# A change to a kernel

A Trainium2 kernel in raw Bass. Each change is traced through the code before it is run; then its result is given, and at the end why.

## The inputs

From the reference program:

~~~python
kernel_name = 'mk_gps_d1_gnn_r8_d5b3b2'
~~~

The reference program's inputs, by name, type and shape:

~~~text
x: float32 [1250, 512]
src: int32 [21250]
dst: int32 [21250]
L0_gnn_W1: float32 [512, 512]
L0_gnn_b1: float32 [512]
L0_gnn_W2: float32 [512, 512]
L0_gnn_b2: float32 [512]
L0_mix_w: float32 [256, 512]
L0_mix_Wkqv: float32 [512, 1536]
L0_mix_bkqv: float32 [1536]
L0_mix_Wo: float32 [512, 512]
L0_mix_bo: float32 [512]
L0_mix_W1: float32 [512, 512]
L0_mix_b1: float32 [512]
L0_mix_W2: float32 [512, 512]
L0_mix_b2: float32 [512]
L0_mix_g1: float32 [512]
L0_mix_be1: float32 [512]
L0_mix_g2: float32 [512]
L0_mix_be2: float32 [512]
L0_ffn_router_w: float32 [512, 8]
L0_ffn_router_b: float32 [8]
L0_ffn_gate_up_proj: float32 [8, 512, 2048]
L0_ffn_gate_up_proj_bias: float32 [8, 2048]
L0_ffn_down_proj: float32 [8, 1024, 512]
L0_ffn_down_proj_bias: float32 [8, 512]
~~~

## The kernel

This version passes the check below. Parts that the changes do not touch are left out, as marked.

~~~python
from contextlib import ExitStack
import concourse.bass as bass
from concourse import mybir
ALU = mybir.AluOpType
ACT = mybir.ActivationFunctionType
AX_X = mybir.AxisListType.X
F32 = mybir.dt.float32
F32R = mybir.dt.float32r
BF16 = mybir.dt.bfloat16
I32 = mybir.dt.int32
U32 = mybir.dt.uint32
I16 = mybir.dt.int16
P = 128
BANK = 512
EPS = 1e-5
ATT_EPS = 1e-8
def bass_gps_gnn_performer_moe(nc, x, src, dst, gw1, gb1, gw2, gb2, w, wkqv, bkqv, wo, bo, w1, b1, w2, b2,
                               g1, be1, g2, be2, rw, rb, wgu, bgu, wd, bd, out):
    N, D = x.shape
    E = src.shape[0]
    M = w.shape[0]
    NX = rw.shape[1]
    I = wd.shape[1]
    TOP = 2
    NT = -(-N // P)
    KD = D // P
    KM = M // P
    KI = I // P
    LAST = N - (NT - 1) * P
    ET = -(-E // P)
    EFULL = E // P
    EREST = E - EFULL * P
    LONG_SHIFT = 5
    assert (P << LONG_SHIFT) <= 1 << 12
    NOWHERE = 2047
    SLOTS = (TOP * N + NX * (P - 1)) // P
    SLOTS_MIN = -(-TOP * N // P)
    RING = 4
    assert D == BANK and EREST and ET + RING - 1 <= 2 * P and M % P == 0
    def rows(t):
        return P if t < NT - 1 else LAST
    COLS = [(a, min(BANK, N - a)) for a in range(0, N, BANK)]
    NC = len(COLS)
    TPC = BANK // P
    a_n = 0
    def a_stage(n):
        nonlocal a_n
        a_n += n
        return a_n - n
    A_VEC = a_stage(1)
    A_WT = a_stage(KM)
    A_Z = a_stage(KD * NC)
    A_XMT = a_stage(KD * NC)
    A_KQ = a_stage(2 * KD * NC)
    A_KP = a_stage(NT)
    A_QP = a_stage(NT)
    A_QPT = a_stage(KM * NC)
    A_R = a_stage(KD * NC)
    A_KPTV = a_stage(KM)
    A_ATT = a_stage(KD * NC)
    A_H = a_stage(KD * NC)
    A_G = a_stage(KD * NC)
    A_X2T = a_stage(NT)
    A_END = a_n
    D_EDGE, D_RANGE, D_XDK, D_V = 0, 1, 2, 3
    D_XDQ = D_V + NT
    D_KSUM = D_XDQ + 1
    D_Y = D_KSUM + 1
# ... lines 69 to 77 left out
    D_RANK = d_last
    D_SLOT = D_RANK + 1
    with ExitStack() as ctx:
        def sb(name, shape, dt=F32):
            return ctx.enter_context(nc.sbuf_tensor(name, shape, dt))
        def sem(name):
            return ctx.enter_context(nc.semaphore(name))
# ... lines 85 to 87 left out
        HALF = 2 * KD * N + NT * M
        assert NT * N <= HALF
        XL = -(-NT * N // 8) * 8
# ... lines 91 to 93 left out
        arena = sb("arena", [P, B5 + NT * D])
        CW = KD * BANK
        GC, DC = 2 * I // BANK, KI // KD
# ... lines 97 to 102 left out
        def t3(ap, n):
            return ap.rearrange("p (a b) -> p a b", a=n)
# ... lines 105 to 109 left out
        f_sp = nc.alloc_sbuf_tensor_at("features_split", [P, 2, KD, N], F32R, offset=arena_at)
# ... lines 111 to 123 left out
        f_whole = t3(arena[:, B2:B2 + KD * N], KD)
        zero = arena[:, B2:B2 + D]
        gT = f_whole
        zT = t3(arena[:, B4:B4 + KD * N], KD)
        rT = zT
        sq_k, sq_q = (t3(arena[:, o:o + 2 * N], 2) for o in (2 * KD * N, B2 + NT * M))
        RW = NT * P + P
# ... lines 131 to 140 left out
        WSZ = KD * D
# ... lines 142 to 144 left out
        EW = N + (NT - 1) * P
# ... lines 146 to 158 left out
        BIAS_STEP = WSZ + KD * M
# ... lines 160 to 171 left out
        V_G1, V_BE1, V_G2, V_BE2, V_GB1, V_B1, V_BK, V_BQ = (KD * i for i in range(8))
# ... lines 173 to 208 left out
        def r1_take(n):
            nonlocal o
            o += n
            assert o <= NT * D
            return r1[:, o - n:o]
# ... lines 214 to 216 left out
        KT = TOP * NT
# ... lines 218 to 245 left out
        CB = 4
        yg = arena[:, 0:CB * TOP * D].rearrange("p (b k c) -> p b k c", b=CB, k=TOP)
        ob = t3(arena[:, CB * TOP * D:CB * (TOP + 1) * D], CB)
        ps = ctx.enter_context(nc.psum_tensor("ps", [P, 8, BANK], F32))
        x2_d = nc.dram_tensor("x2_scratch", (N, D), F32, kind="Internal").ap()
        y_d = nc.dram_tensor("y_scratch", (SLOTS * P, D), F32, kind="Internal").ap()
# ... lines 252 to 258 left out
        a_in, a_out = sem("act_tile_full"), sem("act_tile_out")
        d_in, d_out = sem("dve_tile_full"), sem("dve_tile_out")
        range_ready = sem("edge_ranges_ready")
        oh_ready, oh_free = sem("onehots_ready"), sem("onehots_free")
        c_full, c_out = sem("counts_full"), sem("counts_out")
        ct_full, ct_out = sem("countsT_full"), sem("countsT_out")
        sq_ready, ks_ready = sem("squares_ready"), sem("keys_sum_ready")
        nmr_ready, xn_ready = sem("nmr_ready"), sem("xn_ready")
        xh_ready, xl_ready = sem("xn_leading_ready"), sem("xn_rest_ready")
        sl_hi, sl_ready = sem("slice_leading"), sem("slice_ready")
        wv_hi, wv_ready = sem("wv_leading"), sem("wv_ready")
        f_mid, f_hi, f_ready = (sem(n) for n in ("features_unsplit", "features_leading", "features_ready"))
        xm_ready, yh_ready = sem("xm_ready"), sem("yhat_ready")
        xy_ready = sem("x_plus_y_ready")
        xn2_ready = sem("xn2_ready")
        st_x2 = [sem(f"x2_stored{i}") for i in range(2)]
        y_ready = sem("y_rows_ready")
        msk_ready, slot_ready, route_ready, exp_in, exp_out = (sem(n) for n in (
            "mask_ready", "slot_onehots_ready", "route_ready", "gate_exp_in", "gate_exp_out"))
        zero_ready, st_zero = sem("zeros_ready"), sem("zeros_stored")
        gu_raw = [sem(f"gate_up_chunk_loaded{i}") for i in range(2)]
# ... lines 280 to 294 left out
        SLICES = [(wt, col0 + b * P, n0 + b * NC)
                  for wt, col0, n0 in ((kqv_s, 0, A_KQ), (kqv_s, D, A_KQ + KD * NC), (gw1_s, 0, A_R), (w1_s, 0, A_G))
                  for b in range(KD)]
        S_K, S_Q, S_R, S_G = (i * KD for i in range(4))
        def slice_of(n):
            return slices[n // S_G][:, n % 2]
        def whole_slice(n):
            wt, col, n0 = SLICES[n]
            return wt[:, :, col:col + P]
        def tiled(ap):
            return ap.rearrange("(k p) n -> p k n", p=P)
        def one_row(ap):
            return ap.rearrange("(a n) -> a n", a=1)
        @block.sync
        def _(sp):
# ... lines 310 to 332 left out
            for to, f in ((wo_s, wo), (w1_s, w1), (w2_s, w2)):
                sp.dma_start(to, tiled(f)).then_inc(ld_ow1w2, 16)
            sp.wait_ge(a_in, A_R + KD * NC)
            sp.dma_start(gw2_s, tiled(gw2)).then_inc(ld_gw2, 16)
            def load_gate_up(e, c):
                w_e = wgu[bass.ds(e, 1), :, c * BANK:(c + 1) * BANK] if not isinstance(e, int) else \
                    wgu[e:e + 1, :, c * BANK:(c + 1) * BANK]
                sp.dma_start(t3(raw_gu[c % 2], KD), w_e.rearrange("a (k p) n -> p (a k) n", p=P))\
                    .then_inc(gu_raw[c % 2], 16)
            def load_down(e, h):
                w_e = wd[bass.ds(e, 1), h * CW // KD:(h + 1) * CW // KD, :] if not isinstance(e, int) else \
                    wd[e:e + 1, h * CW // KD:(h + 1) * CW // KD, :]
                sp.dma_start(t3(raw_d[h], KD), w_e.rearrange("a (k p) n -> p (a k) n", p=P)).then_inc(d_raw[h], 16)
# ... lines 346 to 348 left out
            load_gate_up(0, 1)
            sp.wait_ge(a_in, A_G + KD * NC)
            load_down(0, 0)
            for t in range(NT):
# ... lines 353 to 394 left out
        def _(pool):
            n_link = 0
            def link(ins):
                nonlocal n_link
                n_link += 1
                ins.then_inc(pch, 1)
                pool.wait_ge(pch, n_link)
            link(nc.gpsimd.memset(ident[:, :], 0.0))
            nc.gpsimd.affine_select(out=ident[:, :], in_=ident[:, :], compare_op=ALU.not_equal, fill=1.0, base=0,
# ... lines 404 to 411 left out
            nc.gpsimd.iota(iota16[:, :], pattern=[[1, NT * P]], base=0, channel_multiplier=0,
                           allow_small_or_imprecise_dtypes=True).then_inc(consts, 1)
            nc.gpsimd.iota(erow[:, 4, 0:ET], pattern=[[1, ET]], base=0, channel_multiplier=0,
                           allow_small_or_imprecise_dtypes=True).then_inc(consts, 1)
            link(nc.gpsimd.memset(e_id[:, :], 0.0))
            nc.gpsimd.affine_select(out=e_id[:, (NT - 1) * P:NT * P], in_=e_id[:, (NT - 1) * P:NT * P],
# ... lines 418 to 420 left out
            nc.gpsimd.affine_select(out=tri_b[:, :], in_=ones_b[:, :], compare_op=ALU.is_gt, fill=0.0, base=0,
                                    pattern=[[1, P]], channel_multiplier=-1).then_inc(consts, 1)
            pool.wait_ge(st_zero, 16 * (SLOTS - SLOTS_MIN))
            for t in range(NT):
                r = rows(t)
                pool.wait_ge(xh_ready, t + 1)
                nc.gpsimd.tensor_tensor(xl[0:r, t, :], xn[0:r, t, :], xh[0:r, t, :].bitcast(F32), ALU.subtract)\
                    .then_inc(xl_ready, 1)
            def slice_rest(*ns):
                for n in ns:
                    pool.wait_ge(sl_hi, n + 1)
                    nc.gpsimd.tensor_tensor(slice_of(n)[:, 1], whole_slice(n), slice_of(n)[:, 0].bitcast(F32),
                                            ALU.subtract).then_inc(sl_ready, 1)
            def features_rest(n0):
                for b in range(KD):
                    for c, (a, m) in enumerate(COLS):
                        pool.wait_ge(f_hi, n0 + b * NC + c + 1)
                        nc.gpsimd.tensor_tensor(f_sp[:, 1, b, a:a + m], f_whole[:, b, a:a + m],
                                                f_sp[:, 0, b, a:a + m].bitcast(F32), ALU.subtract).then_inc(f_ready, 1)
            slice_rest(0, 1)
            features_rest(0)
            slice_rest(*range(2, S_R + 2))
            for k in range(KD):
                pool.wait_ge(wv_hi, k + 1)
                nc.gpsimd.tensor_tensor(wv_sp[:, k, D:2 * D], kqv_s[:, k, 2 * D:3 * D], wv_sp[:, k, 0:D].bitcast(F32),
                                        ALU.subtract).then_inc(wv_ready, 1)
            for b in range(KD):
                pool.wait_ge(f_hi, KD * NC + b + 1)
                nc.gpsimd.tensor_tensor(f_sp[:, 1, b, :], zT[:, b, :], f_sp[:, 0, b, :].bitcast(F32), ALU.subtract)\
                    .then_inc(f_ready, 1)
            slice_rest(S_R + 2, S_R + 3)
            pool.wait_ge(ld_rows, 6 * 16)
            link(nc.gpsimd.tensor_tensor(b2_b[:, :], b2_b[:, :], gb2_b[:, :], ALU.add))
            slice_rest(S_G, S_G + 1)
            for t in range(NT):
                pool.wait_ge(y_ready, t + 1)
                r = rows(t)
                link(nc.gpsimd.tensor_tensor(xr[0:r, t, :], xr[0:r, t, :], v[0:r, t, :], ALU.add))
                nc.gpsimd.tensor_tensor(xr[0:r, t, :], xr[0:r, t, :], b2_b[0:r, :], ALU.add).then_inc(xy_ready, 1)
            features_rest(KD * NC + KD)
            slice_rest(S_G + 2, S_G + 3)
            pool.wait_ge(xy_ready, NT)
            nc.gpsimd.iota(iota1[:, :], pattern=[[1, NX]], base=1, channel_multiplier=0,
                           allow_small_or_imprecise_dtypes=True).then_inc(consts, 1)
            nc.gpsimd.iota(iota_s[:, :], pattern=[[1, SLOTS]], base=0, channel_multiplier=0,
                           allow_small_or_imprecise_dtypes=True).then_inc(consts, 1)
            nc.gpsimd.iota(t3(tile_no, TOP), pattern=[[0, TOP], [1, NT]], base=0, channel_multiplier=0,
                           allow_small_or_imprecise_dtypes=True).then_inc(consts, 1)
            nc.gpsimd.iota(iota_c[:, :], pattern=[[1, P]], base=0, channel_multiplier=0,
                           allow_small_or_imprecise_dtypes=True).then_inc(consts, 1)
            pool.sem_inc(gu_split, 1)
            pool.sem_inc(d_split, DC)
            for c in range(GC):
                pool.wait_ge(gu_hi, c + 1)
                nc.gpsimd.tensor_tensor(w_sp[:, c, 1, :], raw_gu[c % 2], w_sp[:, c, 0, :].bitcast(F32), ALU.subtract)\
                    .then_inc(gu_split, 1)
            for h in range(DC):
                pool.wait_ge(d_hi, h + 1)
                nc.gpsimd.tensor_tensor(w_sp[:, GC + h, 1, :], raw_d[h], w_sp[:, GC + h, 0, :].bitcast(F32),
                                        ALU.subtract).then_inc(d_split, 1)
            pool.wait_ge(route_ready, 1)
            for i in range(2):
                pool.wait_ge(st_x2[i], 16 * (NT // 2))
            last = nc.gpsimd.value_load(last_i[0:1, 1:2], min_val=SLOTS_MIN - 1, max_val=SLOTS - 1)
            pool.sem_inc(xt_full, 1)
            with pool.Fori(0, last + 1) as s:
                pool.wait_ge(xt_full, s + 1)
                nc.gpsimd.tensor_copy(idx_s[:, :], idx_i[:, bass.ds(s, 1)]).then_inc(idx_ready, 1)
                pool.wait_ge(idx_ready, s + 1)
                pool.sem_inc(pool_passed, 1)
                nc.gpsimd.indirect_dma_start(xs, None, x2_d, bass.IndirectOffsetOnAxis(ap=idx_s[:, :], axis=0),
                                             bounds_check=N - 1).then_inc(gath, 16)
                pool.wait_ge(gath, (s + 1) * 16)
            pool.wait_ge(y_st, nc.gpsimd.snap((last + 3) * 16))
            pool.sem_inc(pool_passed, 1)
            for t in range(NT):
                r = rows(t)
                if t >= CB:
                    pool.wait_ge(o_ready, t - CB + 1)
                for k in range(TOP):
                    nc.gpsimd.indirect_dma_start(yg[0:r, t % CB, k, :], None, y_d,
# ... lines 502 to 504 left out
        def _(act):
            n_sqrt = 0
            def sqrt(a, b):
                nonlocal n_sqrt
                n_sqrt += 1
                act.wait_ge(sq_in, n_sqrt)
                nc.scalar.activation(sd[:, a:b], ve[:, a:b], ACT.Sqrt).then_inc(sq_out, 1)
            def full(n):
                act.wait_ge(a_in, n + 1)
                return ps[:, n % 4, :]
            def slice_hi(n):
                if n in (S_K, S_R, S_G):
                    act.wait_ge(*{S_K: (ld_kqv, 16), S_R: (ld_gw1, 16), S_G: (ld_ow1w2, 3 * 16)}[n])
                if n % S_G >= 2:
                    act.wait_ge(a_in, SLICES[n - 2][2] + NC)
                nc.scalar.copy(slice_of(n)[:, 0], whole_slice(n)).then_inc(sl_hi, 1)
            def features_hi(n0):
                for b in range(KD):
                    for c, (a, m) in enumerate(COLS):
                        act.wait_ge(f_mid, n0 + b * NC + c + 1)
                        nc.scalar.copy(f_sp[:, 0, b, a:a + m], f_whole[:, b, a:a + m]).then_inc(f_hi, 1)
            def linear(to, n0, cols, fn, bias, n_slice, n_last):
                for b in range(KD):
                    if b and n_slice + b + 1 <= n_last:
                        slice_hi(n_slice + b + 1)
                    for c, (a, m) in enumerate(cols):
                        bank = full(n0 + b * NC + c)
                        nc.scalar.activation(to[:, b, a:a + m], bank[:, 0:m], fn,
                                             bias=vT[:, bias + b:bias + b + 1]).then_inc(a_out, 1)
            nc.scalar.copy(vT[:, :], full(A_VEC)[:, 0:8 * KD]).then_inc(a_out, 1)
            for m in range(KM):
# ... lines 536 to 544 left out
            for j in range(NT + 1):
# ... lines 546 to 551 left out
                if j == 0:
                    sqrt(0, NT)
                    sqrt(0, NT)
                    for t in range(NT):
# ... lines 556 to 558 left out
                        nc.scalar.activation(xn[0:r, t, :], xr[0:r, t, :], ACT.Identity, scale=rstd[0:r, t:t + 1],
                                             bias=nmr[0:r, t:t + 1]).then_inc(xn_ready, 1)
                    for t in range(NT):
                        act.wait_ge(xn_ready, t + 1)
                        nc.scalar.copy(xh[0:rows(t), t, :], xn[0:rows(t), t, :]).then_inc(xh_ready, 1)
                if j == 1:
                    act.wait_ge(nmr_ready, 2)
                    for t in range(NT):
                        r = rows(t)
                        act.wait_ge(xl_ready, t + 1)
                        nc.scalar.activation(xm[0:r, t, :], xn[0:r, t, :], ACT.Copy,
                                             scale=rstd2[0:r, t:t + 1]).then_inc(xm_ready, 1)
                if j < NT:
                    for g in range(NC):
# ... lines 573 to 577 left out
                        def turned(to):
                            nc.scalar.copy(to[:, TPC * g:TPC * g + whole, j * P:j * P + r], bank[:, 0:whole, 0:r])\
                                .then_inc(ct_out, 1)
                            if whole < TPC:
                                nc.scalar.copy(to[0:LAST, NT - 1, j * P:j * P + r], bank[0:LAST, whole, 0:r])\
                                    .then_inc(ct_out, 1)
# ... lines 584 to 590 left out
            for b in range(KD):
                for c, (a, m) in enumerate(COLS):
                    nc.scalar.copy(zT[:, b, a:a + m], full(A_Z + b * NC + c)[:, 0:m]).then_inc(a_out, 1)
            features_hi(0)
            linear(kT, A_KQ, COLS, ACT.Identity, V_BK, S_K, S_Q)
            slice_hi(S_Q + 1)
            linear(qT, A_KQ + KD * NC, COLS, ACT.Identity, V_BQ, S_Q, S_R)
            slice_hi(S_R + 1)
            act.wait_ge(sl_ready, S_R)
            for k in range(KD):
                nc.scalar.copy(wv_sp[:, k, 0:D], kqv_s[:, k, 2 * D:3 * D]).then_inc(wv_hi, 1)
            for i, (to, n0, d0) in enumerate(((kp, A_KP, D_XDK), (qp, A_QP, D_XDQ))):
                if i:
                    act.wait_ge(d_in, D_V + NT)
                    for b in range(KD):
                        nc.scalar.copy(f_sp[:, 0, b, :], zT[:, b, :]).then_inc(f_hi, 1)
                act.wait_ge(d_out, d0 + 1)
                for t in range(NT):
# ... lines 609 to 626 left out
            def gate_up_hi(i, c):
                act.wait_ge(gu_raw[c % 2], i * 32 + 16 * (c // 2 + 1))
                nc.scalar.copy(w_sp[:, c, 0, :], raw_gu[c % 2]).then_inc(gu_hi, 1)
            def down_hi(i, h):
                act.wait_ge(d_raw[h], i * 16 + 16)
                nc.scalar.copy(w_sp[:, GC + h, 0, :], raw_d[h]).then_inc(d_hi, 1)
# ... lines 633 to 652 left out
            def xsT_out(s):
                act.wait_ge(xt_full, s + 2)
                if not (isinstance(s, int) and s == 0):
                    act.wait_ge(gu_full, s * GC)
                nc.scalar.copy(xT_sp[:, 0, :], ps[:, 7, :]).then_inc(xt_hi, 1)
# ... lines 658 to 679 left out
            def change_down(s):
                changed = nc.scalar.value_load(change_i[0:1, bass.ds(s - 1, 1)], min_val=0, max_val=1)
                i = nc.scalar.snap(nc.scalar.value_load(place_i[0:1, bass.ds(s, 1)], min_val=0, max_val=NX - 1))
                with act.If(changed):
                    act.wait_ge(dn_full, s)
                    for h in range(DC):
                        down_hi(i, h)
            def aT_out(n):
                for h in range(2):
                    act.wait_ge(at_full, 2 * n + h)
                    nc.scalar.copy(aT_sp[:, 0, h * BANK:(h + 1) * BANK], ps[:, 4 + h, :]).then_inc(at_hi, 1)
            def store(n):
                act.wait_ge(slot_done, n + 1)
                act.wait_ge(y_st, 16 * (n + 1))
                act.dma_start(y_d[bass.ds((n - 1) * P, P), :], ybuf[:, (n - 1) % 2, :]).then_inc(y_st, 16)
# ... lines 695 to 711 left out
        def _(dve):
            n_link = 0
            def link(ins):
                nonlocal n_link
                n_link += 1
                ins.then_inc(dch, 1)
                dve.wait_ge(dch, n_link)
            def full(n):
                dve.wait_ge(d_in, n + 1)
                return ps[:, 4 + n % 4, :]
            n_sqrt = 0
            def stats(t, rows_of):
                r = rows(t)
                link(nc.vector.bn_stats(st6[0:r, t, :], rows_of[0:r, t, :]))
                link(nc.vector.bn_aggr(mv[0:r, t, :], st6[0:r, t, :]))
            def rstds(a, b):
                nonlocal n_sqrt
                n_sqrt += 1
                nc.vector.tensor_scalar(ve[:, a:b], mv[:, a:b, 1], EPS, None, ALU.add).then_inc(sq_in, 1)
                dve.wait_ge(sq_out, n_sqrt)
                link(nc.vector.reciprocal(rstd[:, a:b], sd[:, a:b]))
            def normed(to, rows_of, t):
                r = rows(t)
                return nc.vector.tensor_scalar(to, rows_of[0:r, t, :], mv[0:r, t, 0:1], rstd[0:r, t:t + 1],
                                               ALU.subtract, ALU.mult)
# ... lines 737 to 796 left out
                    nc.vector.scalar_tensor_tensor(out=nmr[:, :], in0=mv[:, :, 0], scalar=-1.0, in1=rstd[:, :],
                                                   op0=ALU.mult, op1=ALU.mult).then_inc(nmr_ready, 1)
                    n_sqrt += 1
                    link(nc.vector.tensor_tensor(ve[:, :], mv[:, :, 1], rstd[:, :], ALU.mult))
                    link(nc.vector.tensor_tensor(ve[:, :], ve[:, :], rstd[:, :], ALU.mult))
                    nc.vector.tensor_scalar(ve[:, :], ve[:, :], EPS, None, ALU.add).then_inc(sq_in, 1)
                if j == 1:
                    dve.wait_ge(sq_out, n_sqrt)
                    nc.vector.reciprocal(rstd2[:, :], sd[:, :]).then_inc(nmr_ready, 1)
            def features(n0, n, scale, bias):
                for b in range(KD):
                    for c, (a, m) in enumerate(COLS):
                        i = b * NC + c
                        dve.wait_ge(a_in, n0 + i + 1)
                        nc.vector.tensor_scalar(f_whole[:, b, a:a + m], ps[:, (n0 + i) % 4, 0:m],
                                                vT[:, scale + b:scale + b + 1], vT[:, bias + b:bias + b + 1],
                                                ALU.mult, ALU.add).then_inc(f_mid, 1)
            dve.wait_ge(a_out, A_XMT)
            features(A_XMT, 0, V_G1, V_BE1)
            dve.wait_ge(a_out, A_KQ + KD * NC)
            def squares(xT, sq):
                for b in range(KD):
                    ins = nc.vector.tensor_tensor(sq[:, min(b, 1), :], xT[:, b, :], xT[:, b, :], ALU.mult)
                    link(ins)
                    if b:
                        ins = nc.vector.tensor_tensor(sq[:, 0, :], sq[:, 0, :], sq[:, 1, :], ALU.add)
                        link(ins)
                dve.sem_inc(sq_ready, 1)
            squares(kT, sq_k)
            nc.vector.tensor_scalar(xdn[:, 0:NT], full(D_XDK)[:, 0:NT], -0.5, None, ALU.mult).then_inc(d_out, 1)
            dve.wait_ge(a_out, A_KQ + 2 * KD * NC)
            dve.wait_ge(a_in, A_KP + NT)
            squares(qT, sq_q)
            dve.wait_ge(ld_rows, 6 * 16)
            for t in range(NT):
                r = rows(t)
                nc.vector.tensor_tensor(v[0:r, t, :], full(D_V + t)[0:r, :], bv_b[0:r, :], ALU.add).then_inc(d_out, 1)
            nc.vector.tensor_scalar(xdn[:, NT:2 * NT], full(D_XDQ)[:, 0:NT], -0.5, None, ALU.mult).then_inc(d_out, 1)
            dve.wait_ge(a_out, A_R + KD * NC)
            for t in range(1, NT):
                r = rows(t)
                link(nc.vector.tensor_tensor(kpsum[0:r, :], kp[0:r, 0, :] if t == 1 else kpsum[0:r, :], kp[0:r, t, :],
                                             ALU.add))
            dve.sem_inc(ks_ready, 1)
            nc.vector.tensor_copy(ksum, full(D_KSUM)[:, 0:M]).then_inc(d_out, 1)
            dve.wait_ge(d_out, D_KSUM + 1)
            link(nc.vector.memset(den[:, :], 1.0))
            dve.wait_ge(a_out, A_QP + NT)
# ... lines 845 to 855 left out
                dve.sem_inc(d_out, 1)
                nc.vector.tensor_tensor(v[0:r, t, :], v[0:r, t, :], bo_b[0:r, :], ALU.add).then_inc(y_ready, 1)
                dve.wait_ge(y_ready, t + 1)
                stats(t, v)
                if t % TPC == TPC - 1 or t == NT - 1:
                    a = t - t % TPC
                    rstds(a, t + 1)
                    for u in range(a, t + 1):
                        normed(yhat[0:rows(u), u, :], v, u).then_inc(yh_ready, 1)
            features(A_H, KD * NC, V_G2, V_BE2)
            link(nc.vector.memset(logit[:, :, :], 0.0))
            for t in range(NT + 2):
                if t < NT:
                    r = rows(t)
                    bank = full(D_X1[t])
                    dve.wait_ge(xy_ready, t + 1)
                    nc.vector.tensor_tensor(xr[0:r, t, :], bank[0:r, :], xr[0:r, t, :], ALU.add).then_inc(d_out, 1)
                    dve.wait_ge(d_out, D_X1[t] + 1)
                    stats(t, xr)
# ... lines 875 to 892 left out
            def across(ap, n):
                return ap.unsqueeze(len(ap.shape)).to_broadcast([*ap.shape, n])
            def down_by(ap, *n):
                for _ in n:
                    ap = ap.unsqueeze(1)
                return ap.to_broadcast([P, *n, ap.shape[-1]])
            nc.vector.tensor_tensor(ex2[:, 0, :], mx8[:, :, 1], mx8[:, :, 0], ALU.subtract).then_inc(exp_in, 1)
            nc.vector.tensor_scalar(lo_j[:, :], piota[:, :], float(LAST), None, ALU.is_lt)
            nc.vector.tensor_scalar(behind, piota[:, :], float(LAST), 64.0 * P, ALU.is_ge, ALU.mult)
# ... lines 902 to 965 left out
            def place_of(s):
                return nc.vector.snap(nc.vector.value_load(place_i[0:1, bass.ds(s, 1)] if not isinstance(s, int) else
                                                           place_i[0:1, s:s + 1], min_val=0, max_val=NX - 1))
            def gate_up_lo(i, c):
                dve.wait_ge(gu_hi, i * GC + (c + 1))
                nc.vector.tensor_tensor(w_sp[:, c, 1, :], raw_gu[c % 2], w_sp[:, c, 0, :].bitcast(F32), ALU.subtract)\
                    .then_inc(gu_split, 1)
            def down_lo(i, h):
                dve.wait_ge(d_hi, i * DC + (h + 1))
                nc.vector.tensor_tensor(w_sp[:, GC + h, 1, :], raw_d[h], w_sp[:, GC + h, 0, :].bitcast(F32),
                                        ALU.subtract).then_inc(d_split, 1)
            def xsT_lo(n):
                dve.wait_ge(xt_hi, n)
                nc.vector.tensor_tensor(xT_sp[:, 1, :], ps[:, 7, :], xT_sp[:, 0, :].bitcast(F32), ALU.subtract)\
                    .then_inc(xt_out, 1)
            def aT_lo(n):
                for h in range(2):
                    dve.wait_ge(at_hi, 2 * n + h)
                    nc.vector.tensor_tensor(aT_sp[:, 1, h * BANK:(h + 1) * BANK], ps[:, 4 + h, :],
                                            aT_sp[:, 0, h * BANK:(h + 1) * BANK].bitcast(F32), ALU.subtract)\
                        .then_inc(at_out, 1)
# ... lines 987 to 1018 left out
            def finish(n):
                h = nc.vector.snap(place_of(n - 1) % 2)
                dve.wait_ge(dn_full, n)
                dve.wait_ge(y_st, 16 * n)
                nc.vector.tensor_tensor(r1[:, bass.ds(((n - 1) % 2) * D, D)], ps[:, 6, :],
                                        bd_b[:, bass.ds(h * D, D)], ALU.add).then_inc(slot_done, 1)
            def change_down(s):
                changed = nc.vector.value_load(change_i[0:1, bass.ds(s - 1, 1)], min_val=0, max_val=1)
                i = place_of(s)
                with dve.If(changed):
                    for h in range(DC):
                        down_lo(i, h)
# ... lines 1031 to 1057 left out
        def _(pe):
            mm, tr = nc.tensor.matmul, nc.tensor.transpose
            def a_tile(n):
                if n >= 4:
                    pe.wait_ge(a_out, n - 3)
                return ps[:, n % 4, :]
            def d_tile(n):
                if n >= 4:
                    pe.wait_ge(d_out, n - 3)
                return ps[:, 4 + n % 4, :]
            def to_cols(n0, rows_of, ready, nb):
                for b in range(nb):
                    for c, (a, m) in enumerate(COLS):
                        bank = a_tile(n0 + b * NC + c)
                        for t in range(TPC * c, min(TPC * c + TPC, NT)):
                            ready(t)
                            r = rows(t)
                            q = tr(bank[:, (t - TPC * c) * P:(t - TPC * c) * P + r], rows_of[0:r, t, b * P:(b + 1) * P],
                                   ident[0:r, 0:r])
                        q.then_inc(a_in, 1)
            def layer(n0, wt, xT, nk):
                for b in range(KD):
                    for c, (a, m) in enumerate(COLS):
                        bank = a_tile(n0 + b * NC + c)
                        for k in range(nk):
                            q = mm(bank[:, 0:m], wt[:, k, b * P:(b + 1) * P], xT[:, k, a:a + m],
                                   start=(k == 0), stop=(k == nk - 1))
                        q.then_inc(a_in, 1)
            PARTS = ((0, 0), (0, 1), (1, 0))
            def split_layer(n0, n_slice, ready):
                pe.wait_ge(f_ready, ready)
                for b in range(KD):
                    pe.wait_ge(sl_ready, n_slice + b + 1)
                    wt = slice_of(n_slice + b)
                    for c, (a, m) in enumerate(COLS):
                        bank = a_tile(n0 + b * NC + c)
                        for k in range(KD):
                            for i, (u, w) in enumerate(PARTS):
                                q = mm(bank[:, 0:m], wt[:, u, k, :], f_sp[:, w, k, a:a + m],
                                       start=(k == 0 and i == 0), stop=(k == KD - 1 and i == 2))
                        q.then_inc(a_in, 1)
            def to_features(n0, n, rows_of, ready):
                for b in range(KD):
                    for c, (a, m) in enumerate(COLS):
                        i = b * NC + c
                        if i >= 4:
                            pe.wait_ge(f_mid, n + i - 3)
                        else:
                            pe.wait_ge(a_out, n0 + i - 3)
                        bank = ps[:, (n0 + i) % 4, :]
                        for t in range(TPC * c, min(TPC * c + TPC, NT)):
                            ready(t)
                            r = rows(t)
                            q = tr(bank[:, (t - TPC * c) * P:(t - TPC * c) * P + r], rows_of[0:r, t, b * P:(b + 1) * P],
                                   ident[0:r, 0:r])
                        q.then_inc(a_in, 1)
                pe.wait_ge(f_mid, n + KD * NC)
                pe.sem_inc(a_out, KD * NC)
            pe.wait_ge(consts, 1)
# ... lines 1117 to 1140 left out
            def range_of(j):
                word = nc.tensor.snap(nc.tensor.value_load(rng_i[j:j + 1, 2:3], min_val=256,
                                                           max_val=((ET >> LONG_SHIFT) + 1 << 16) - 1))
                nc.tensor.reg_add(long_ranges, long_ranges, nc.tensor.snap(word >> 16))
                return (nc.tensor.snap(word % 256, min_val=0, max_val=ET - 1),
                        nc.tensor.snap((word >> 8) % 256, min_val=1, max_val=ET))
# ... lines 1147 to 1151 left out
            def turn_counts(j):
                for g in range(NC):
                    n = NC * j + g
                    pe.wait_ge(c_out, NC * j + g + 1)
                    if n >= 2:
                        before = n - 2
                        pe.wait_ge(ct_out, (NC + 1) * (before // NC) + (before % NC + 1 if before % NC < NC - 1 else NC + 1))
                    bank = ps[:, 6 + n % 2, :]
                    for i in range(TPC * g, min(TPC * g + TPC, NT)):
                        r = rows(i)
                        q = tr(bank[0:r, (i - TPC * g) * P:(i - TPC * g + 1) * P], c_stage[:, i * P:i * P + r], ident[:, :])
                    q.then_inc(ct_full, 1)
# ... lines 1164 to 1187 left out
            def neighbours(first, second, counts):
                for b in range(KD):
                    for c, (a, m) in enumerate(COLS):
                        bank = a_tile(A_Z + b * NC + c)
                        for i in range(NT):
                            r = rows(i)
                            for part in (first, second):
                                q = mm(bank[:, 0:m], part[0:r, i, b * P:(b + 1) * P], counts[0:r, i, a:a + m],
                                       start=(i == 0 and part is first), stop=(i == NT - 1 and part is second))
                        q.then_inc(a_in, 1)
            with pe.If_eq(long_ranges, 0):
                neighbours(xh, xl, cT_r)
            with pe.If_ne(long_ranges, 0):
                neighbours(xh.bitcast(F32), xl.bitcast(F32), cT)
            to_features(A_XMT, 0, xm, lambda t: pe.wait_ge(xm_ready, t + 1))
            split_layer(A_KQ, S_K, KD * NC)
            split_layer(A_KQ + KD * NC, S_Q, KD * NC)
            def squares(n, count, sq):
                pe.wait_ge(sq_ready, count)
                bank = d_tile(n)
                for t in range(NT):
                    r = rows(t)
                    q = mm(bank[0:r, t:t + 1], sq[:, 0, t * P:t * P + r], ones[:, 0:1], start=True, stop=True)
                q.then_inc(d_in, 1)
            def random_features(n0, xT):
                for t in range(NT):
                    r = rows(t)
                    bank = a_tile(n0 + t)
                    for k in range(KD):
                        q = mm(bank[0:r, 0:M], xT[:, k, t * P:t * P + r], wT[:, k, :], start=(k == 0), stop=(k == KD - 1))
                    q.then_inc(a_in, 1)
# ... lines 1219 to 1223 left out
                bank = d_tile(D_V + t)
                for k in range(KD):
                    for i, (u, w) in enumerate(PARTS):
                        q = mm(bank[0:r, :], f_sp[:, u, k, t * P:t * P + r], wv_sp[:, k, w * D:(w + 1) * D],
                               start=(k == 0 and i == 0), stop=(k == KD - 1 and i == 2))
                q.then_inc(d_in, 1)
            squares(D_XDQ, 2, sq_q)
            random_features(A_QP, qT)
            to_cols(A_QPT, qp, lambda t: pe.wait_ge(a_out, A_QP + t + 1), KM)
            split_layer(A_R, S_R, KD * NC + KD)
            pe.wait_ge(ks_ready, 1)
            mm(d_tile(D_KSUM)[:, 0:M], ones[:, :], kpsum, start=True, stop=True).then_inc(d_in, 1)
            pe.wait_ge(d_out, D_V + NT)
            for b in range(KM):
                bank = a_tile(A_KPTV + b)
                for t in range(NT):
                    r = rows(t)
                    q = mm(bank, kp[0:r, t, b * P:(b + 1) * P], v[0:r, t, :], start=(t == 0), stop=(t == NT - 1))
                q.then_inc(a_in, 1)
            pe.wait_ge(a_out, A_KPTV + KM)
            layer(A_ATT, kptvT, qpT, KM)
            pe.wait_ge(ld_ow1w2, 3 * 16)
            pe.wait_ge(a_out, A_ATT + KD * NC)
            for t in range(NT):
                r = rows(t)
                bank = d_tile(D_Y + t)
                for k in range(KD):
                    q = mm(bank[0:r, :], attT[:, k, t * P:t * P + r], wo_s[:, k, :], start=(k == 0), stop=(k == KD - 1))
                q.then_inc(d_in, 1)
            to_features(A_H, KD * NC, yhat, lambda t: pe.wait_ge(yh_ready, t + 1))
            split_layer(A_G, S_G, 2 * KD * NC + KD)
            pe.wait_ge(a_out, A_G + KD * NC)
            pe.wait_ge(ld_gw2, 16)
            for t in range(NT + 2):
                if t < NT:
                    r = rows(t)
                    bank = d_tile(D_X1[t])
                    for k in range(KD):
                        mm(bank[0:r, :], gT[:, k, t * P:t * P + r], w2_s[:, k, :], start=(k == 0), stop=False)
                    for k in range(KD):
# ... lines 1264 to 1298 left out
            def place_of(s):
                return nc.tensor.snap(nc.tensor.value_load(place_i[0:1, bass.ds(s, 1)] if not isinstance(s, int) else
                                                           place_i[0:1, s:s + 1], min_val=0, max_val=NX - 1))
            def turn_xs(n):
                pe.wait_ge(gath, 16 * n)
                for k in range(KD):
                    q = tr(ps[:, 7, k * P:(k + 1) * P], xs[:, k * P:(k + 1) * P], ident[:, :])
                q.then_inc(xt_full, 1)
            def split_product(bank, rows_sp, at, c, first, last):
                for k in range(KD):
                    for n, (a, b) in enumerate(((0, 0), (0, 1), (1, 0))):
                        q = mm(bank, rows_sp[:, a, at + k * P:at + (k + 1) * P],
                               w_sp[:, c, b, k * BANK:(k + 1) * BANK],
                               start=(first and k == 0 and n == 0), stop=(last and k == KD - 1 and n == 2))
                return q
            def gate_up(s, place, chunks, first=False):
                for c in chunks:
                    if c == 0:
                        pe.wait_ge(xt_out, s + 1)
                    if c % 2 == 0 and not first:
                        pe.wait_ge(*((g_out, s) if c == 0 else (gu_out, 2 * s)))
                    pe.wait_ge(gu_split, place * GC + (c + 2))
                    split_product(ps[:, c, :], xT_sp, 0, c, True, True).then_inc(gu_full, 1)
            def turn_act(n):
                pe.wait_ge(a_ready, n)
                for h in range(2):
                    for k in range(4):
                        i = 4 * h + k
                        q = tr(ps[:, 4 + h, k * P:(k + 1) * P], a_s[:, i * P:(i + 1) * P], ident[:, :])
                    q.then_inc(at_full, 1)
            def down(n):
                place = place_of(n - 1)
                pe.wait_ge(slot_done, n)
                for h in range(DC):
                    pe.wait_ge(d_split, place * DC + (DC + h + 1))
                    pe.wait_ge(at_out, 2 * n + h)
                    q = split_product(ps[:, 6, :], aT_sp, h * BANK, GC + h, h == 0, h == DC - 1)
                q.then_inc(dn_full, 1)
# ... lines 1337 to 1353 left out
_INS = ['x', 'src', 'dst', 'L0_gnn_W1', 'L0_gnn_b1', 'L0_gnn_W2', 'L0_gnn_b2', 'L0_mix_w', 'L0_mix_Wkqv',
# ... lines 1355 to 1357 left out
_OUTS = [((1250, 512), 'float32')]
def kernel(**inputs):
# ... lines 1360 to 1365 left out
    for name in _INS:
        a = _np.ascontiguousarray(inputs[name])
        arrays[f"in_{name}_dram"] = a
        args.append(nc.dram_tensor(f"in_{name}_dram", a.shape, _mybir.dt.from_np(a.dtype), kind="ExternalInput").ap())
    for i, (shape, dtype) in enumerate(_OUTS):
        dt = _mybir.dt.from_np(_np.dtype(dtype))
        args.append(nc.dram_tensor(f"out_{i}_dram", shape, dt, kind="ExternalOutput").ap())
# ... lines 1373 to 1377 left out
~~~

## The check

Each version is built for the chip and then run in the instruction-level simulator with its race detector on. The run must end, and the outputs must be finite and agree with the reference within bounds. A version can fail by a data race, a semaphore race, a deadlock, NaN or inf, wrong values, a read of memory that it has not written, or a refusal by the build. The simulator fills memory that was never written with NaN and refuses most reads of bytes that still belong to an earlier tile.

## Change 1, to the kernel above

~~~diff
--- before.py
+++ after.py
@@ -267,7 +267,8 @@
         xh_ready, xl_ready = sem("xn_leading_ready"), sem("xn_rest_ready")
         sl_hi, sl_ready = sem("slice_leading"), sem("slice_ready")
         wv_hi, wv_ready = sem("wv_leading"), sem("wv_ready")
-        f_mid, f_hi, f_ready = (sem(n) for n in ("features_unsplit", "features_leading", "features_ready"))
+        f_mid, f_hi, f_even, f_odd = (sem(n) for n in (
+            "features_unsplit", "features_leading", "features_even_ready", "features_odd_ready"))
         xm_ready, yh_ready = sem("xm_ready"), sem("yhat_ready")
         xy_ready = sem("x_plus_y_ready")
         xn2_ready = sem("xn2_ready")
@@ -432,11 +433,11 @@
                     nc.gpsimd.tensor_tensor(slice_of(n)[:, 1], whole_slice(n), slice_of(n)[:, 0].bitcast(F32),
                                             ALU.subtract).then_inc(sl_ready, 1)
             def features_rest(n0):
-                for b in range(KD):
-                    for c, (a, m) in enumerate(COLS):
-                        pool.wait_ge(f_hi, n0 + b * NC + c + 1)
+                for c, (a, m) in enumerate(COLS):
+                    for b in range(0, KD, 2):
+                        pool.wait_ge(f_hi, n0 + c * KD + b + 1)
                         nc.gpsimd.tensor_tensor(f_sp[:, 1, b, a:a + m], f_whole[:, b, a:a + m],
-                                                f_sp[:, 0, b, a:a + m].bitcast(F32), ALU.subtract).then_inc(f_ready, 1)
+                                                f_sp[:, 0, b, a:a + m].bitcast(F32), ALU.subtract).then_inc(f_even, 1)
             slice_rest(0, 1)
             features_rest(0)
             slice_rest(*range(2, S_R + 2))
@@ -444,10 +445,10 @@
                 pool.wait_ge(wv_hi, k + 1)
                 nc.gpsimd.tensor_tensor(wv_sp[:, k, D:2 * D], kqv_s[:, k, 2 * D:3 * D], wv_sp[:, k, 0:D].bitcast(F32),
                                         ALU.subtract).then_inc(wv_ready, 1)
-            for b in range(KD):
+            for b in range(0, KD, 2):
                 pool.wait_ge(f_hi, KD * NC + b + 1)
                 nc.gpsimd.tensor_tensor(f_sp[:, 1, b, :], zT[:, b, :], f_sp[:, 0, b, :].bitcast(F32), ALU.subtract)\
-                    .then_inc(f_ready, 1)
+                    .then_inc(f_even, 1)
             slice_rest(S_R + 2, S_R + 3)
             pool.wait_ge(ld_rows, 6 * 16)
             link(nc.gpsimd.tensor_tensor(b2_b[:, :], b2_b[:, :], gb2_b[:, :], ALU.add))
@@ -519,9 +520,9 @@
                     act.wait_ge(a_in, SLICES[n - 2][2] + NC)
                 nc.scalar.copy(slice_of(n)[:, 0], whole_slice(n)).then_inc(sl_hi, 1)
             def features_hi(n0):
-                for b in range(KD):
-                    for c, (a, m) in enumerate(COLS):
-                        act.wait_ge(f_mid, n0 + b * NC + c + 1)
+                for c, (a, m) in enumerate(COLS):
+                    for b in range(KD):
+                        act.wait_ge(f_mid, n0 + c * KD + b + 1)
                         nc.scalar.copy(f_sp[:, 0, b, a:a + m], f_whole[:, b, a:a + m]).then_inc(f_hi, 1)
             def linear(to, n0, cols, fn, bias, n_slice, n_last):
                 for b in range(KD):
@@ -804,13 +805,17 @@
                     dve.wait_ge(sq_out, n_sqrt)
                     nc.vector.reciprocal(rstd2[:, :], sd[:, :]).then_inc(nmr_ready, 1)
             def features(n0, n, scale, bias):
-                for b in range(KD):
-                    for c, (a, m) in enumerate(COLS):
-                        i = b * NC + c
+                for c, (a, m) in enumerate(COLS):
+                    for b in range(KD):
+                        i = c * KD + b
                         dve.wait_ge(a_in, n0 + i + 1)
                         nc.vector.tensor_scalar(f_whole[:, b, a:a + m], ps[:, (n0 + i) % 4, 0:m],
                                                 vT[:, scale + b:scale + b + 1], vT[:, bias + b:bias + b + 1],
                                                 ALU.mult, ALU.add).then_inc(f_mid, 1)
+                    for b in range(1, KD, 2):
+                        dve.wait_ge(f_hi, n + c * KD + b + 1)
+                        nc.vector.tensor_tensor(f_sp[:, 1, b, a:a + m], f_whole[:, b, a:a + m],
+                                                f_sp[:, 0, b, a:a + m].bitcast(F32), ALU.subtract).then_inc(f_odd, 1)
             dve.wait_ge(a_out, A_XMT)
             features(A_XMT, 0, V_G1, V_BE1)
             dve.wait_ge(a_out, A_KQ + KD * NC)
@@ -832,6 +837,10 @@
                 r = rows(t)
                 nc.vector.tensor_tensor(v[0:r, t, :], full(D_V + t)[0:r, :], bv_b[0:r, :], ALU.add).then_inc(d_out, 1)
             nc.vector.tensor_scalar(xdn[:, NT:2 * NT], full(D_XDQ)[:, 0:NT], -0.5, None, ALU.mult).then_inc(d_out, 1)
+            for b in range(1, KD, 2):
+                dve.wait_ge(f_hi, KD * NC + b + 1)
+                nc.vector.tensor_tensor(f_sp[:, 1, b, :], zT[:, b, :], f_sp[:, 0, b, :].bitcast(F32), ALU.subtract)\
+                    .then_inc(f_odd, 1)
             dve.wait_ge(a_out, A_R + KD * NC)
             for t in range(1, NT):
                 r = rows(t)
@@ -1084,22 +1093,24 @@
                                    start=(k == 0), stop=(k == nk - 1))
                         q.then_inc(a_in, 1)
             PARTS = ((0, 0), (0, 1), (1, 0))
-            def split_layer(n0, n_slice, ready):
-                pe.wait_ge(f_ready, ready)
+            def split_layer(n0, n_slice, ready, by_c=False):
                 for b in range(KD):
                     pe.wait_ge(sl_ready, n_slice + b + 1)
                     wt = slice_of(n_slice + b)
                     for c, (a, m) in enumerate(COLS):
                         bank = a_tile(n0 + b * NC + c)
+                        if b == 0:
+                            for f in (f_even, f_odd):
+                                pe.wait_ge(f, (ready + (c * KD if by_c else 0) + KD) // 2)
                         for k in range(KD):
                             for i, (u, w) in enumerate(PARTS):
                                 q = mm(bank[:, 0:m], wt[:, u, k, :], f_sp[:, w, k, a:a + m],
                                        start=(k == 0 and i == 0), stop=(k == KD - 1 and i == 2))
                         q.then_inc(a_in, 1)
             def to_features(n0, n, rows_of, ready):
-                for b in range(KD):
-                    for c, (a, m) in enumerate(COLS):
-                        i = b * NC + c
+                for c, (a, m) in enumerate(COLS):
+                    for b in range(KD):
+                        i = c * KD + b
                         if i >= 4:
                             pe.wait_ge(f_mid, n + i - 3)
                         else:
@@ -1200,8 +1211,8 @@
             with pe.If_ne(long_ranges, 0):
                 neighbours(xh.bitcast(F32), xl.bitcast(F32), cT)
             to_features(A_XMT, 0, xm, lambda t: pe.wait_ge(xm_ready, t + 1))
-            split_layer(A_KQ, S_K, KD * NC)
-            split_layer(A_KQ + KD * NC, S_Q, KD * NC)
+            split_layer(A_KQ, S_K, 0, True)
+            split_layer(A_KQ + KD * NC, S_Q, KD * (NC - 1))
             def squares(n, count, sq):
                 pe.wait_ge(sq_ready, count)
                 bank = d_tile(n)
@@ -1230,7 +1241,7 @@
             squares(D_XDQ, 2, sq_q)
             random_features(A_QP, qT)
             to_cols(A_QPT, qp, lambda t: pe.wait_ge(a_out, A_QP + t + 1), KM)
-            split_layer(A_R, S_R, KD * NC + KD)
+            split_layer(A_R, S_R, KD * NC)
             pe.wait_ge(ks_ready, 1)
             mm(d_tile(D_KSUM)[:, 0:M], ones[:, :], kpsum, start=True, stop=True).then_inc(d_in, 1)
             pe.wait_ge(d_out, D_V + NT)
@@ -1251,7 +1262,7 @@
                     q = mm(bank[0:r, :], attT[:, k, t * P:t * P + r], wo_s[:, k, :], start=(k == 0), stop=(k == KD - 1))
                 q.then_inc(d_in, 1)
             to_features(A_H, KD * NC, yhat, lambda t: pe.wait_ge(yh_ready, t + 1))
-            split_layer(A_G, S_G, 2 * KD * NC + KD)
+            split_layer(A_G, S_G, KD * NC + KD, True)
             pe.wait_ge(a_out, A_G + KD * NC)
             pe.wait_ge(ld_gw2, 16)
             for t in range(NT + 2):
~~~

### Trace

1. The diff, hunk by hunk.
 - Semaphores: `f_ready` is replaced by `f_even` and `f_odd`, one more semaphore in all.
 - Pool `features_rest`: column group outer, block inner, even `b` only, incrementing `f_even`.
 - Pool z split: even `b` only, incrementing `f_even`.
 - ACT `features_hi`: column group outer, same total of increments on `f_hi`.
 - DVE `features`: column group outer; after each group it subtracts odd blocks into `f_sp[:, 1, b, a:a + m]`, waits on `f_hi`, increments `f_odd`.
 - DVE after the D_XDQ evacuation: odd blocks of the z split, incrementing `f_odd`.
 - PE `split_layer`: waits per column group on both semaphores, inside `b == 0`.
 - PE `to_features`: column group outer, banks `(n0 + i) % 4` with `i = c * KD + b`.
 - Callers: the `ready` numbers change.

2. Sizes. The output is (1250, 512), so N = 1250, D = 512, NT = 10, KD = 4, and `COLS` = (0, 512), (512, 512), (1024, 226), NC = 3. KD * NC = 12. KD is even, so each group gives 2 even and 2 odd blocks.

3. Does the new PE/DVE/ACT index order agree? PE tile `i` is `c * 4 + b`; DVE reads bank `(n0 + i) % 4` after `a_in >= n0 + i + 1` with the same `i`; ACT waits `f_mid >= n0 + 4c + b + 1`. Trip i = 0 is (c0, b0), trip i = 5 is (c1, b1), trip i = 11 is (c2, b3) in all three. PE reuses a bank at i >= 4 after `f_mid >= n + i - 3`: i = 4 needs tile 0 evacuated, i = 11 needs tile 7. The banks are closed by `pe.wait_ge(f_mid, n + i - 3)`.

4. Can the new DVE wait in the first call lock up? `features(A_XMT, 0, ...)`: after f_mid reaches 4, DVE waits `f_hi >= 0 + 0 + 1 + 1 = 2`, then 4. ACT's `features_hi(0)` needs only f_mid 1 to 4, already given, and comes after the zT copies, which DVE also awaited through `dve.wait_ge(a_out, A_XMT)`. Group 1 needs f_hi 6 and 8, group 2 needs 10 and 12; ACT supplies them from f_mid 5 to 12. PE needs only f_mid. The chain moves forward. In this call the k-th f_hi increment is the k-th copy, so `f_hi >= n + c*KD + b + 1` does cover block (c, b), and it also closes the DVE read of its own `f_whole` through f_mid.

5. PE totals. After the first features, f_even = f_odd = 6. `split_layer(A_KQ, S_K, 0, True)` waits (0 + 4c + 4)/2 = 2, 4, 6. S_Q waits (8 + 4)/2 = 6. After the z split both are 8, and A_R waits (12 + 4)/2 = 8. After the second features both run to 14, and A_G waits (16 + 4c + 4)/2 = 10, 12, 14. Each group's wait in the `b == 0` pass precedes all later `b` passes over that group, so later passes are covered. Each semaphore has one incrementing engine, so no mixed increments meet a wait.

6. Is the DVE z split safe? It waits `f_hi >= 12 + b + 1`, that is 14 and 16. ACT gives increments 13 to 16 with `nc.scalar.copy(f_sp[:, 0, b, :], zT[:, b, :])`, after `act.wait_ge(d_in, D_V + NT)`, so PE's V products from the old `f_sp` have finished; the low half is overwritten only after that. The ACT copies precede its `act.wait_ge(d_out, d0 + 1)`, and DVE raises D_XDQ's d_out before waiting, so no cycle forms. rT aliases zT, but rT follows a_in of A_R, which follows f_odd 8. This closes.

7. Operand legality: the new DVE `tensor_tensor` reads SBUF `f_whole` or `zT` and SBUF `f_sp` and writes SBUF over all 128 partitions, all starting at partition 0, so the quadrant hazard that the Trainium skill describes on its VectorE page does not arise. The same operands in the same dtypes were taken by Pool. Nothing here touches PSUM.

8. Second call: `features(A_H, KD * NC, V_G2, V_BE2)`, so n = 12. The argument n is the f_mid base: `pe.wait_ge(f_mid, n + i - 3)` with n = 12 is right, since 12 f_mid increments came before. But what is the f_hi base? f_hi had 12 from the first features and 4 from the z split, so 16. Pool confirms this: `features_rest(KD * NC + KD)` uses base 16 for its f_hi waits. The new DVE line reuses n = 12: `dve.wait_ge(f_hi, n + c * KD + b + 1)`.

9. The trips. c = 0, b = 1: DVE waits f_hi >= 14; the copy of that block is increment 18. c = 0, b = 3: waits 16, the copy is increment 20. DVE itself waited for f_hi 16 in the z split, so both waits are already met with no new copy. c = 1, b = 1: waits 18, needs 22. c = 2, b = 3: waits 24, needs 28. All six waits are short by KD = 4.

10. Does something else order ACT's copy before the DVE read? ACT's `nc.scalar.copy(f_sp[:, 0, b, a:a + m], f_whole[...])` starts after f_mid and ends with f_hi. Between DVE's f_mid for (c0, b3) and its subtraction there is only the satisfied f_hi wait; the a_in waits on PE depend on f_mid only, never on f_hi. So DVE reads `f_sp[:, 0, 1, 0:512]` while ACT's write to the same bytes is unordered with it. The ACT call for this pass lies in left-out lines, but Pool's base of 16 and the f_mid chain show its place.

11. A second unordered pair follows: DVE reads `f_whole[:, b, a:a + m]` that it wrote itself, and without the f_hi round trip nothing waits on that write. For c0, b = 3 the write is two instructions back. The Trainium skill states that the VectorE drain does not make a same-engine read-after-write safe.

12. Would the failure show as something other than a race? Nothing blocks: the waits are too low, so no deadlock. The bytes of `f_sp[:, 0]` held older data, so a stale read gives wrong low parts, or is refused by the simulator as an earlier tile's bytes. The race detector sees the unordered ACT write and DVE read in any schedule, ahead of the comparison of values.

13. Weighing. The first pass, the z split, the PE counts and the bank order all close. The second pass waits on f_hi with the f_mid base, missing the 4 increments of the z split, and leaves the DVE read of `f_sp[:, 0, b]` unordered with ACT's write. The forecast is a data race, met in the second `features` call; wrong values are the lesser alternative.

Verdict before the run: it fails with a data race (chance of passing: 3 in 100).

### Result

The version failed with a data race.

~~~text
RaceCondition: Single-core race (core 0)
READ(arena) without proper synchronization with prior op WRITE(arena) which is DVE instruction #587, but this READ is only synchronized with DVE instructions through #583.
Prior Instruction I-3198 : DVE TensorScalarPtr wait:S[act_tile_full]>=105 out=[dt.float32@arena_set+13810:[[27864, 128], [1, 512]]] in=[dt.float32@ps_set:[[4096, 128], [1, 512]], dt.float32@vT_set+9:[[32, 128], [1, 1]], dt.float32@vT_set+13:[[32, 128], [1, 1]]] op0=AluOpType.mult reverse0=False op1=AluOpType.add reverse1=False apply_transpose=False is_tensor_scalar_addr=False is_scalar_tensor_tensor=False is_tensor_tensor_scan=False negate_second_output=False  update:S[features_unsplit]++1
Current Instruction I-3204 : DVE TensorTensor wait:S[features_leading]>=14 out=[dt.float32r@features_split_55_set+6250:[[10000, 128], [1, 512]]] in=[dt.float32@arena_set+13810:[[27864, 128], [1, 512]], dt.float32@features_split_55_set+1250:[[10000, 128], [1, 512]]] op=AluOpType.subtract  update:S[features_odd_ready]++1
~~~

## Trying a fix

Steps 8, 9 and 11 found it. `wait:S[features_leading]>=14` is step 9's block b = 1, c = 0, whose copy is increment 18. The reported pair is step 11's: the `arena` read against DVE's own write #587, with synchronization only through #583.

~~~diff
--- before.py
+++ after.py
@@ -814,5 +814,5 @@
                                                 ALU.mult, ALU.add).then_inc(f_mid, 1)
                     for b in range(1, KD, 2):
-                        dve.wait_ge(f_hi, n + c * KD + b + 1)
+                        dve.wait_ge(f_hi, n + (KD if n else 0) + c * KD + b + 1)
                         nc.vector.tensor_tensor(f_sp[:, 1, b, a:a + m], f_whole[:, b, a:a + m],
                                                 f_sp[:, 0, b, a:a + m].bitcast(F32), ALU.subtract).then_inc(f_odd, 1)
~~~

The second call now waits for 18 and 20, 22 and 24, 26 and 28, each the copy of its own block; that copy follows `f_mid`, so DVE's write is ordered too. The first call is unchanged. The new risk is a deadlock if ACT reaches its second `features_hi` late, in a left-out line; it likely needs only `f_mid` there, which DVE gives before each wait. Pool's base of 16 agrees. Chance of passing: 90 in 100.

The patched version passed the check.

The run confirms that the waits of 18 to 28 end without deadlock, race or wrong values, though the patched version was not run on a chip. The patch cures the fault: each DVE read waits for its own block's copy. The try's account of ACT's second `features_hi`, on which this match of count and copy also rests, guessed at left-out lines; Pool's printed base supports it. The change's regrouping and even/odd sharing stay. `KD if n else 0` fits these two calls; a third would need its base recounted.

## Why change 1 failed

A wait on a running count holds a read behind one increment only if it counts every increment that can land before that one; `n`, the base of `f_mid`, leaves out the four increments that the z split gave to `f_hi`. Before the change, Pool alone made the subtraction and waited with the full base of `features_rest(KD * NC + KD)`, and DVE never read `f_whole` back in `features`.

On a chip, the named pair has two other DVE instructions between. The Trainium skill says DVE's drain does not make such a read safe, yet measured one intervening op to remove the staleness. The same wait also leaves the read of `f_sp[:, 0, b]` unordered with ACT's copy, a cross-engine hazard that can give stale data (not run). So harm is likely.

The trace in hindsight. The forecast was right, and steps 8 and 9 decided it; recounted, 14 against 18 and 24 against 28 hold. Step 12's "The race detector sees the unordered ACT write and DVE read" is not borne out by the run: the detector stopped at the `arena` pair, DVE's own write and read, which step 11 listed only as a "second unordered pair". Both come from the one low wait. The ACT pair follows from the code, but no message names it. Step 10 rested on a left-out ACT call, supported by Pool's base. Its "depend on f_mid only", like step 4's "PE needs only f_mid", is too narrow: `to_features` also waits on `a_out` and on `ready(t)`, though on no `f_hi`, so the conclusions hold. The patched version passed with the rest of the change in place, which no run tested hunk by hunk.

To carry over. When a loop that counts on one semaphore gains a wait on another that a different pass also increments, recount the second semaphore's base for every call. A base borrowed from the first can be already met in the later call.
